# Replacing part of the embedding gathers with one-hot fp32r matmuls, and interleaving these table products with the row transposes in a shared fill schedule across the five engines

A Trainium2 kernel in raw Bass, reviewed for correctness before it was run.

## The reference

~~~python
import numpy as np
import jax
import jax.numpy as jnp
def _softmax(x, axis=-1):
    return jax.nn.softmax(x, axis=axis)
def _gelu(x):
    return jax.nn.gelu(x, approximate=True)
def _silu(x):
    return jax.nn.silu(x)
def _sigmoid(x):
    return jax.nn.sigmoid(x)
def _layernorm(x, axis=-1, eps=1e-05):
    m = jnp.mean(x, axis=axis, keepdims=True)
    v = jnp.var(x, axis=axis, keepdims=True)
    return (x - m) / jnp.sqrt(v + eps)
def _scatter_add(tgt, idx, src, axis=0):
    return tgt.at[idx].add(src)
def _segment_sum(src, seg, n):
    return jax.ops.segment_sum(src, seg, n)
kernel_name = 'mk_dlrm_tower_d1_rec_r8_dd72c4'
def setup_inputs(seed: int=0):
    np.random.seed(seed)
    _w = jnp.asarray
    def _rec_inputs():
        import jax
        import jax.numpy as jnp
        _tk = jax.random.key(seed)
        ids = jnp.stack([jax.random.randint(jax.random.fold_in(_tk, 200 + f), (512,), 0, v, jnp.int32) for f, v in enumerate([125000, 1000, 1000, 1250, 1250, 1000, 1000, 12500, 12500, 1250, 1000, 1000, 1250, 1250, 1000, 12500, 1250, 1250, 12500, 1000, 12500, 1250, 12500, 1250, 12500, 1000])], axis=1)
        tbl_0 = 0.05 * jax.random.normal(jax.random.fold_in(_tk, 500 + 0), (125000, 128), jnp.float32)
        tbl_1 = 0.05 * jax.random.normal(jax.random.fold_in(_tk, 500 + 1), (1000, 128), jnp.float32)
        tbl_2 = 0.05 * jax.random.normal(jax.random.fold_in(_tk, 500 + 2), (1000, 128), jnp.float32)
        tbl_3 = 0.05 * jax.random.normal(jax.random.fold_in(_tk, 500 + 3), (1250, 128), jnp.float32)
        tbl_4 = 0.05 * jax.random.normal(jax.random.fold_in(_tk, 500 + 4), (1250, 128), jnp.float32)
        tbl_5 = 0.05 * jax.random.normal(jax.random.fold_in(_tk, 500 + 5), (1000, 128), jnp.float32)
        tbl_6 = 0.05 * jax.random.normal(jax.random.fold_in(_tk, 500 + 6), (1000, 128), jnp.float32)
        tbl_7 = 0.05 * jax.random.normal(jax.random.fold_in(_tk, 500 + 7), (12500, 128), jnp.float32)
        tbl_8 = 0.05 * jax.random.normal(jax.random.fold_in(_tk, 500 + 8), (12500, 128), jnp.float32)
        tbl_9 = 0.05 * jax.random.normal(jax.random.fold_in(_tk, 500 + 9), (1250, 128), jnp.float32)
        tbl_10 = 0.05 * jax.random.normal(jax.random.fold_in(_tk, 500 + 10), (1000, 128), jnp.float32)
        tbl_11 = 0.05 * jax.random.normal(jax.random.fold_in(_tk, 500 + 11), (1000, 128), jnp.float32)
        tbl_12 = 0.05 * jax.random.normal(jax.random.fold_in(_tk, 500 + 12), (1250, 128), jnp.float32)
        tbl_13 = 0.05 * jax.random.normal(jax.random.fold_in(_tk, 500 + 13), (1250, 128), jnp.float32)
        tbl_14 = 0.05 * jax.random.normal(jax.random.fold_in(_tk, 500 + 14), (1000, 128), jnp.float32)
        tbl_15 = 0.05 * jax.random.normal(jax.random.fold_in(_tk, 500 + 15), (12500, 128), jnp.float32)
        tbl_16 = 0.05 * jax.random.normal(jax.random.fold_in(_tk, 500 + 16), (1250, 128), jnp.float32)
        tbl_17 = 0.05 * jax.random.normal(jax.random.fold_in(_tk, 500 + 17), (1250, 128), jnp.float32)
        tbl_18 = 0.05 * jax.random.normal(jax.random.fold_in(_tk, 500 + 18), (12500, 128), jnp.float32)
        tbl_19 = 0.05 * jax.random.normal(jax.random.fold_in(_tk, 500 + 19), (1000, 128), jnp.float32)
        tbl_20 = 0.05 * jax.random.normal(jax.random.fold_in(_tk, 500 + 20), (12500, 128), jnp.float32)
        tbl_21 = 0.05 * jax.random.normal(jax.random.fold_in(_tk, 500 + 21), (1250, 128), jnp.float32)
        tbl_22 = 0.05 * jax.random.normal(jax.random.fold_in(_tk, 500 + 22), (12500, 128), jnp.float32)
        tbl_23 = 0.05 * jax.random.normal(jax.random.fold_in(_tk, 500 + 23), (1250, 128), jnp.float32)
        tbl_24 = 0.05 * jax.random.normal(jax.random.fold_in(_tk, 500 + 24), (12500, 128), jnp.float32)
        tbl_25 = 0.05 * jax.random.normal(jax.random.fold_in(_tk, 500 + 25), (1000, 128), jnp.float32)
        _rk = jax.random.fold_in(_tk, 7)
        r_dense_x = -0.000514642 + 1.00011 * jax.random.normal(jax.random.fold_in(_rk, 101), (512, 128), jnp.float32)
        W_top1 = 0.0456912 * jax.random.normal(jax.random.fold_in(_tk, 801), (479, 512), jnp.float32)
        W_top2 = 0.0441942 * jax.random.normal(jax.random.fold_in(_tk, 802), (512, 256), jnp.float32)
        W_top3 = 0.0625 * jax.random.normal(jax.random.fold_in(_tk, 803), (256, 1), jnp.float32)
        b_top1 = jnp.zeros((512,), jnp.float32)
        b_top2 = jnp.zeros((256,), jnp.float32)
        return (r_dense_x, ids, tbl_0, tbl_1, tbl_2, tbl_3, tbl_4, tbl_5, tbl_6, tbl_7, tbl_8, tbl_9, tbl_10, tbl_11, tbl_12, tbl_13, tbl_14, tbl_15, tbl_16, tbl_17, tbl_18, tbl_19, tbl_20, tbl_21, tbl_22, tbl_23, tbl_24, tbl_25, W_top1, b_top1, W_top2, b_top2, W_top3)
    r_dense_x, ids, tbl_0, tbl_1, tbl_2, tbl_3, tbl_4, tbl_5, tbl_6, tbl_7, tbl_8, tbl_9, tbl_10, tbl_11, tbl_12, tbl_13, tbl_14, tbl_15, tbl_16, tbl_17, tbl_18, tbl_19, tbl_20, tbl_21, tbl_22, tbl_23, tbl_24, tbl_25, W_top1, b_top1, W_top2, b_top2, W_top3 = _rec_inputs()
    def _L0_rec_setup():
        import jax, jax.numpy as jnp
        import numpy as np
        F = 26
        D = 128
        B = 2048
        _TRIU_I, _TRIU_J = np.triu_indices(F + 1, k=1)
        _TRIU_I = jnp.asarray(_TRIU_I)
        _TRIU_J = jnp.asarray(_TRIU_J)
        key = jax.random.key(seed)
        k1, k2 = jax.random.split(key)
        sparse_x = jax.random.normal(k1, (B, F, D), dtype=jnp.float32)
        dense_x = jax.random.normal(k2, (B, D), dtype=jnp.float32)
        return {'sparse_x': sparse_x, 'dense_x': dense_x}
    _L0_rec_all = _L0_rec_setup()
    _L0_rec_in = {k: v for k, v in _L0_rec_all.items() if k in ()}
    del _L0_rec_all
    return {'r_dense_x': r_dense_x, 'ids': ids, 'tbl_0': tbl_0, 'tbl_1': tbl_1, 'tbl_2': tbl_2, 'tbl_3': tbl_3, 'tbl_4': tbl_4, 'tbl_5': tbl_5, 'tbl_6': tbl_6, 'tbl_7': tbl_7, 'tbl_8': tbl_8, 'tbl_9': tbl_9, 'tbl_10': tbl_10, 'tbl_11': tbl_11, 'tbl_12': tbl_12, 'tbl_13': tbl_13, 'tbl_14': tbl_14, 'tbl_15': tbl_15, 'tbl_16': tbl_16, 'tbl_17': tbl_17, 'tbl_18': tbl_18, 'tbl_19': tbl_19, 'tbl_20': tbl_20, 'tbl_21': tbl_21, 'tbl_22': tbl_22, 'tbl_23': tbl_23, 'tbl_24': tbl_24, 'tbl_25': tbl_25, 'W_top1': W_top1, 'b_top1': b_top1, 'W_top2': W_top2, 'b_top2': b_top2, 'W_top3': W_top3}
def reference(r_dense_x, ids, tbl_0, tbl_1, tbl_2, tbl_3, tbl_4, tbl_5, tbl_6, tbl_7, tbl_8, tbl_9, tbl_10, tbl_11, tbl_12, tbl_13, tbl_14, tbl_15, tbl_16, tbl_17, tbl_18, tbl_19, tbl_20, tbl_21, tbl_22, tbl_23, tbl_24, tbl_25, W_top1, b_top1, W_top2, b_top2, W_top3):
    import jax
    import jax.numpy as jnp
    def _L0_rec_ref(sparse_x, dense_x):
        import jax, jax.numpy as jnp
        import numpy as np
        F = 26
        D = 128
        B = 2048
        _TRIU_I, _TRIU_J = np.triu_indices(F + 1, k=1)
        _TRIU_I = jnp.asarray(_TRIU_I)
        _TRIU_J = jnp.asarray(_TRIU_J)
        combined = jnp.concatenate([sparse_x, dense_x[:, None, :]], axis=1)
        interact = jnp.einsum('bfd,bgd->bfg', combined, combined)
        return interact[:, _TRIU_I, _TRIU_J]
    e = jnp.stack([tbl_0[ids[:, 0]], tbl_1[ids[:, 1]], tbl_2[ids[:, 2]], tbl_3[ids[:, 3]], tbl_4[ids[:, 4]], tbl_5[ids[:, 5]], tbl_6[ids[:, 6]], tbl_7[ids[:, 7]], tbl_8[ids[:, 8]], tbl_9[ids[:, 9]], tbl_10[ids[:, 10]], tbl_11[ids[:, 11]], tbl_12[ids[:, 12]], tbl_13[ids[:, 13]], tbl_14[ids[:, 14]], tbl_15[ids[:, 15]], tbl_16[ids[:, 16]], tbl_17[ids[:, 17]], tbl_18[ids[:, 18]], tbl_19[ids[:, 19]], tbl_20[ids[:, 20]], tbl_21[ids[:, 21]], tbl_22[ids[:, 22]], tbl_23[ids[:, 23]], tbl_24[ids[:, 24]], tbl_25[ids[:, 25]]], axis=1)
    z = _L0_rec_ref(e, r_dense_x)
    z = z.reshape(z.shape[0], -1)
    h = jnp.concatenate([z, r_dense_x], axis=1)
    h = jnp.maximum(h @ W_top1 + b_top1, 0.0)
    h = jnp.maximum(h @ W_top2 + b_top2, 0.0)
    y = h @ W_top3
    return y
_drawn_inputs = setup_inputs
def setup_inputs(seed=0):
    import zlib
    import numpy as np
    out = dict(_drawn_inputs(seed))
    spreads = {'b_top1': (0.0, 0.1), 'b_top2': (0.0, 0.1)}
    factors = {}
    for name, (base, spread) in spreads.items():
        noise = np.random.default_rng([zlib.crc32(name.encode()), seed]).standard_normal(out[name].shape)
        drawn = base * np.exp(spread * noise) if base else spread * noise
        out[name] = jnp.asarray(drawn.astype(out[name].dtype))
    for name, factor in factors.items():
        out[name] = (out[name] * factor).astype(out[name].dtype)
    return out
~~~

## The kernel before

This version passed the check below.

~~~python
from contextlib import ExitStack
import concourse.bass as bass
from concourse import mybir
F32 = mybir.dt.float32
I32 = mybir.dt.int32
ACT = mybir.ActivationFunctionType
ALU = mybir.AluOpType
P = 128
D = 128
TABLES = 26
DENSE = TABLES
SLOTS = 32
GROUP = P // SLOTS
J = TABLES
JR = 4
JB = -(-J // JR)
FIRSTS = [min(JR * jb + JR, J) for jb in range(JB)]
SLOT0 = [sum(FIRSTS[:jb]) for jb in range(JB)]
NSLOT = sum(FIRSTS)
TURN = 4
TURNS = -(-TABLES // TURN)
BANK = 512
def dlrm_tower(nc, ids, tables, dense_t, w1_pairs, w1_dense, b1, w2, b2, w3, eye, out):
    batch = ids.shape[0]
    tiles = batch // P
    groups = P // GROUP
    per_bank = BANK // (GROUP * J)
    dot_banks = groups // per_bank
    n1, n2 = w1_dense.shape[1], w2.shape[2]
    m1, m2 = n1 // P, n2 // P
    DOTB = 3
    ctx = ExitStack()
    with ctx:
        def sb(name, shape, dt=F32):
            return ctx.enter_context(nc.sbuf_tensor(name, shape, dt))
        def sem(name):
            return ctx.enter_context(nc.semaphore(name))
        ids_sb = sb("ids_sb", [P, tiles, TABLES], I32)
        rows = sb("rows", [P, tiles, TABLES, D])
        columns = sb("columns", [P, tiles, P, SLOTS])
        dots = sb("dots", [P, 2, JB * JR, groups])
        pairs_by_sample = sb("pairs_by_sample", [P, GROUP, NSLOT])
        pairs = sb("pairs", [NSLOT, GROUP, JR, groups])
        h1 = sb("h1", [P, m1, P])
        h2 = sb("h2", [P, m2, P])
        y_sb = sb("y_sb", [1, batch])
        dense_sb = sb("dense_sb", [P, batch])
        eye_sb = sb("eye_sb", [P, P])
        w1p = sb("w1p", [NSLOT, JR, n1])
        w1d = sb("w1d", [P, n1])
        w2_sb = sb("w2_sb", [P, m1, n2])
        w3_sb = sb("w3_sb", [P, m2])
        b1_sb = sb("b1_sb", [P, m1])
        b2_sb = sb("b2_sb", [P, m2])
        turn_ps = ctx.enter_context(nc.psum_tensor("turn_ps", [P, 2, TURN, P], F32))
        dot_ps = ctx.enter_context(nc.psum_tensor("dot_ps", [P, DOTB, BANK], F32))
        mid_ps = ctx.enter_context(nc.psum_tensor("mid_ps", [P, 2, 4, P], F32))
        end_ps = ctx.enter_context(nc.psum_tensor("end_ps", [P, 4, P], F32))
        ids_in = sem("ids_in")
        eye_in = sem("eye_in")
        dense_in = sem("dense_in")
        w1_in = sem("w1_in")
        w2_in = sem("w2_in")
        small_in = sem("small_in")
        gathered = [[sem(f"gathered_{t}_{q}") for q in range(TURNS)] for t in range(tiles)]
        zeroed = sem("zeroed")
        dense_set = sem("dense_set")
        turned = sem("turned")
        columns_set = sem("columns_set")
        dotted = sem("dotted")
        dots_set = sem("dots_set")
        dots_turned = sem("dots_turned")
        by_sample = sem("by_sample")
        pairs_turned = sem("pairs_turned")
        pairs_set = sem("pairs_set")
        h1_done = sem("h1_done")
        h1_set = sem("h1_set")
        h2_done = sem("h2_done")
        h2_set = sem("h2_set")
        y_done = sem("y_done")
        y_set = sem("y_set")
        y_out = sem("y_out")
        block = ctx.enter_context(nc.Block())
        @block.sync
        def _(sp):
            sp.dma_start(ids_sb[:, :, :], ids.rearrange("(t p) f -> p t f", p=P)).then_inc(ids_in, 16)
            sp.dma_start(eye_sb[:, :], eye).then_inc(eye_in, 16)
            sp.dma_start(dense_sb[:, :], dense_t).then_inc(dense_in, 16)
            sp.dma_start(w1p[:, :, :], w1_pairs).then_inc(w1_in, 16)
            sp.dma_start(w1d[:, :], w1_dense).then_inc(w1_in, 16)
            sp.dma_start(w2_sb[:, :, :], w2).then_inc(w2_in, 16)
            sp.dma_start(b1_sb[:, :], b1).then_inc(small_in, 16)
            sp.dma_start(b2_sb[:, :], b2).then_inc(small_in, 16)
            sp.dma_start(w3_sb[:, :], w3).then_inc(small_in, 16)
            sp.wait_ge(y_set, tiles)
            sp.dma_start(out.rearrange("b a -> a b"), y_sb[:, :]).then_inc(y_out, 16)
            sp.wait_ge(y_out, 16)
        @block.gpsimd
        def _(pool):
            pool.wait_ge(ids_in, 16)
            for t in range(tiles):
                for f in range(TABLES):
                    nc.gpsimd.indirect_dma_start(
                        out=rows[:, t, f, :], out_offset=None, in_=tables[f],
                        in_offset=bass.IndirectOffsetOnAxis(ap=ids_sb[:, t, f:f + 1], axis=0),
                    ).then_inc(gathered[t][f // TURN], 16)
        @block.tensor
        def _(pe):
            bank = 0
            dot = 0
            for t in range(tiles):
                if t == 0:
                    pe.wait_ge(eye_in, 16)
                for q in range(TURNS):
                    fs = range(q * TURN, min(q * TURN + TURN, TABLES))
                    pe.wait_ge(gathered[t][q], 16 * len(fs))
                    if bank >= 2:
                        pe.wait_ge(columns_set, bank - 1)
                    for f in fs:
                        last = nc.tensor.transpose(turn_ps[:, bank % 2, f % TURN, :], rows[:, t, f, :], eye_sb[:, :])
                    last.then_inc(turned, 1)
                    bank += 1
                if t == 0:
                    pe.wait_ge(zeroed, 2)
                pe.wait_ge(dense_set, t + 1)
                pe.wait_ge(columns_set, bank)
                for k in range(dot_banks):
                    if dot >= DOTB:
                        pe.wait_ge(dots_set, dot - DOTB + 1)
                    for c in range(per_bank):
                        g = k * per_bank + c
                        group = columns[:, t, g * GROUP:(g + 1) * GROUP, :]
                        last = nc.tensor.matmul(
                            dot_ps[:, dot % DOTB, c * GROUP * J:(c + 1) * GROUP * J],
                            group.rearrange("d s f -> d (s f)"), group[:, :, 1:1 + J],
                            start=True, stop=True)
                    last.then_inc(dotted, 1)
                    dot += 1
                if t:
                    pe.wait_ge(h1_set, m1 * t)
                pe.wait_ge(dots_set, dot)
                for jb in range(JB):
                    last = nc.tensor.transpose(
                        mid_ps[:, jb // 4, jb % 4, :],
                        dots[:, t % 2, jb * JR:(jb + 1) * JR, :].rearrange("p j g -> p (j g)"), eye_sb[:, :])
                    if jb in (3, JB - 1):
                        last.then_inc(dots_turned, 1)
                if t:
                    pe.wait_ge(y_set, t)
                pe.wait_ge(by_sample, 2 * (t + 1))
                for s in range(GROUP):
                    last = nc.tensor.transpose(end_ps[0:NSLOT, s, :], pairs_by_sample[:, s, :], eye_sb[:, :])
                last.then_inc(pairs_turned, 1)
                if t == 0:
                    pe.wait_ge(w1_in, 32)
                dense = dense_sb[:, t * P:(t + 1) * P].rearrange("d (g s) -> d s g", s=GROUP)
                for m in range(m1):
                    hidden = mid_ps[:, m // 2, m % 2, :]
                    nc.tensor.matmul(hidden, w1d[:, m * P:(m + 1) * P], dense, start=True, stop=False)
                    if m == 0:
                        pe.wait_ge(pairs_set, t + 1)
                    for jr in range(JR):
                        last = nc.tensor.matmul(hidden, w1p[:, jr, m * P:(m + 1) * P], pairs[:, :, jr, :],
                                                start=False, stop=jr == JR - 1)
                    if m % 2:
                        last.then_inc(h1_done, 1)
                if t == 0:
                    pe.wait_ge(w2_in, 16)
                for n in range(m2):
                    for m in range(m1):
                        if n == 0:
                            pe.wait_ge(h1_set, m1 * t + m + 1)
                        last = nc.tensor.matmul(end_ps[:, n, :], w2_sb[:, m, n * P:(n + 1) * P], h1[:, m, :],
                                                start=m == 0, stop=m == m1 - 1)
                last.then_inc(h2_done, 1)
                if t == 0:
                    pe.wait_ge(small_in, 48)
                pe.wait_ge(h2_set, m2 * (t + 1))
                for n in range(m2):
                    last = nc.tensor.matmul(end_ps[0:1, m2, :], w3_sb[:, n:n + 1], h2[:, n, :],
                                            start=n == 0, stop=n == m2 - 1)
                last.then_inc(y_done, 1)
        @block.scalar
        def _(act):
            bank = 0
            for t in range(tiles):
                for q in range(TURNS):
                    n = min(TURN, TABLES - q * TURN)
                    act.wait_ge(turned, bank + 1)
                    nc.scalar.activation(
                        columns[:, t, :, q * TURN:q * TURN + n].rearrange("d b f -> d f b"),
                        turn_ps[:, bank % 2, 0:n, :], ACT.Copy).then_inc(columns_set, 1)
                    bank += 1
                act.wait_ge(pairs_turned, t + 1)
                nc.scalar.activation(pairs.rearrange("p s j g -> p s (j g)"), end_ps[0:NSLOT, :, :],
                                     ACT.Copy).then_inc(pairs_set, 1)
                if t == 0:
                    act.wait_ge(small_in, 48)
                for m in range(m1):
                    if m % 2 == 0:
                        act.wait_ge(h1_done, 2 * t + m // 2 + 1)
                    nc.scalar.activation(h1[:, m, :], mid_ps[:, m // 2, m % 2, :], ACT.Relu,
                                         bias=b1_sb[:, m:m + 1]).then_inc(h1_set, 1)
                act.wait_ge(h2_done, t + 1)
                if t:
                    act.wait_ge(y_done, t)
                for n in range(m2):
                    nc.scalar.activation(h2[:, n, :], end_ps[:, n, :], ACT.Relu,
                                         bias=b2_sb[:, n:n + 1]).then_inc(h2_set, 1)
        @block.vector
        def _(dve):
            nc.vector.memset(columns[:, :, :, DENSE + 1:SLOTS], 0.0).then_inc(zeroed, 1)
            nc.vector.memset(dots[:, :, J:JB * JR, :], 0.0).then_inc(zeroed, 1)
            dve.wait_ge(dense_in, 16)
            for t in range(tiles):
                nc.vector.tensor_copy(columns[:, t, :, DENSE], dense_sb[:, t * P:(t + 1) * P]).then_inc(dense_set, 1)
            dot = 0
            for t in range(tiles):
                for k in range(dot_banks):
                    dve.wait_ge(dotted, dot + 1)
                    if t >= 2 and k == 0:
                        dve.wait_ge(dots_turned, 2 * (t - 1))
                    for s in range(GROUP):
                        lanes = slice(s * SLOTS, (s + 1) * SLOTS)
                        products = dot_ps[lanes, dot % DOTB, 0:per_bank * GROUP * J].rearrange(
                            "p (g s j) -> p g s j", s=GROUP, j=J)[:, :, s, :]
                        last = nc.vector.tensor_copy(
                            dots[lanes, t % 2, 0:J, k * per_bank:(k + 1) * per_bank].rearrange("p j g -> p g j"),
                            products)
                    last.then_inc(dots_set, 1)
                    dot += 1
                if t:
                    dve.wait_ge(pairs_turned, t)
                for jb in range(JB):
                    if jb in (0, 4):
                        dve.wait_ge(dots_turned, 2 * t + jb // 4 + 1)
                    last = nc.vector.tensor_copy(
                        pairs_by_sample[:, :, SLOT0[jb]:SLOT0[jb] + FIRSTS[jb]],
                        mid_ps[:, jb // 4, jb % 4, :].rearrange("p (s i) -> p s i", s=GROUP)[:, :, 0:FIRSTS[jb]])
                    if jb in (3, JB - 1):
                        last.then_inc(by_sample, 1)
                dve.wait_ge(y_done, t + 1)
                nc.vector.tensor_copy(y_sb[:, t * P:(t + 1) * P].rearrange("p (g s) -> p s g", s=GROUP),
                                      end_ps[0:1, m2, :].rearrange("p (s g) -> p s g", s=GROUP)).then_inc(y_set, 1)
def kernel(r_dense_x, ids, W_top1, b_top1, W_top2, b_top2, W_top3, **tables):
    import numpy as np
    import concourse.bacc as bacc
    from concourse.bass_utils import run_bass_kernel_spmd
    W_top1 = np.asarray(W_top1)
    row_of = np.zeros((TABLES + 1, TABLES + 1), np.int64)
    first, second = np.triu_indices(TABLES + 1, k=1)
    row_of[first, second] = np.arange(len(first))
    w1_pairs = np.zeros((NSLOT, JR, W_top1.shape[1]), W_top1.dtype)
    for jb in range(JB):
        for jr in range(JR):
            j = jb * JR + jr
            for i in range(min(j + 1, FIRSTS[jb]) if j < J else 0):
                w1_pairs[SLOT0[jb] + i, jr] = W_top1[row_of[i, j + 1]]
    def on_partitions(a):
        return np.asarray(a).reshape(-1, P, *np.asarray(a).shape[1:]).swapaxes(0, 1)
    arrays = {f"tbl_{f}": np.asarray(tables[f"tbl_{f}"]) for f in range(TABLES)}
    arrays |= {
        "ids": np.asarray(ids), "dense_t": np.asarray(r_dense_x).T, "w1_pairs": w1_pairs,
        "w1_dense": W_top1[len(first):], "b1": on_partitions(b_top1), "w2": on_partitions(W_top2),
        "b2": on_partitions(b_top2), "w3": on_partitions(W_top3)[:, :, 0], "eye": np.eye(P, dtype=np.float32),
    }
    arrays = {f"in_{k}": np.ascontiguousarray(a) for k, a in arrays.items()}
    nc = bacc.Bacc("TRN2", target_bir_lowering=False, num_devices=1)
    ap = {k[3:]: nc.dram_tensor(k, a.shape, mybir.dt.from_np(a.dtype), kind="ExternalInput").ap() for k, a in arrays.items()}
    out = nc.dram_tensor("out_y", (ids.shape[0], 1), F32, kind="ExternalOutput").ap()
    dlrm_tower(nc, ap["ids"], [ap[f"tbl_{f}"] for f in range(TABLES)], ap["dense_t"], ap["w1_pairs"],
               ap["w1_dense"], ap["b1"], ap["w2"], ap["b2"], ap["w3"], ap["eye"], out)
    return run_bass_kernel_spmd(nc, [arrays], core_ids=[0]).results[0]["out_y"]
~~~

## The change

The eight hottest 1000-row tables are no longer fetched row by row for every sample. Each is loaded whole, split into a high and a low float32r part, and multiplied by a one-hot matrix of the ids, so the embedding columns come straight out of the TensorEngine already turned. Features are reordered so that the small tables hold the last slots, and a static plan of table products ("h") and gather transposes ("t") places this work before the dots, before the pair turn and before the dense layers of each tile. This is meant to relieve the GPSIMD gather queue and fill idle TensorEngine time.

~~~diff
--- before.py
+++ after.py
@@ -1,8 +1,9 @@
 from contextlib import ExitStack
 import concourse.bass as bass
 from concourse import mybir
 F32 = mybir.dt.float32
+F32R = mybir.dt.float32r
 I32 = mybir.dt.int32
 ACT = mybir.ActivationFunctionType
 ALU = mybir.AluOpType
 P = 128
@@ -17,27 +18,69 @@
 FIRSTS = [min(JR * jb + JR, J) for jb in range(JB)]
 SLOT0 = [sum(FIRSTS[:jb]) for jb in range(JB)]
 NSLOT = sum(FIRSTS)
 TURN = 4
-TURNS = -(-TABLES // TURN)
 BANK = 512
-def dlrm_tower(nc, ids, tables, dense_t, w1_pairs, w1_dense, b1, w2, b2, w3, eye, out):
+ROWS1 = 1000
+CH = 8
+RP = ROWS1 // CH
+RP16 = RP // 15 * 15
+SMALL = (1, 2, 5, 6, 10, 11, 14, 19, 25)
+FEATURES = [f for f in range(TABLES) if f not in SMALL] + list(SMALL) + [DENSE]
+HOT_FROM = (22, 18, 18, 18)
+TILES = len(HOT_FROM)
+HOT = list(range(TABLES - 1, min(HOT_FROM) - 1, -1))
+HOT_TILE = [next(t for t in range(TILES) if HOT_FROM[t] <= f) for f in HOT]
+def turns_of(t):
+    return [range(f, min(f + TURN, HOT_FROM[t])) for f in range(0, HOT_FROM[t], TURN)]
+BEFORE_DOTS = ("hthththtthth", "ttt", "ttttt", "ttttt")
+BEFORE_TURN = ("h", "t", "", "")
+BEFORE_LAYER = ("h", "t", "", "")
+def fills():
+    turns = [(t, q) for t in range(TILES) for q in range(len(turns_of(t)))]
+    number = hot = turn = 0
+    out = []
+    for places in zip(BEFORE_DOTS, BEFORE_TURN, BEFORE_LAYER):
+        out.append([])
+        for place in places:
+            out[-1].append([])
+            for kind in place:
+                out[-1][-1].append((number, hot, None) if kind == "h" else (number, None, turns[turn]))
+                hot, turn, number = hot + (kind == "h"), turn + (kind == "t"), number + 1
+    assert hot == len(HOT) and turn == len(turns)
+    return out
+HOTS_FIRST = 5
+HOTS_AFTER = ((5, 6, 7), (), (), ())
+FILLS = fills()
+HOT_FILL = [n for tile in FILLS for place in tile for n, hot, _ in place if hot is not None]
+COMPLETE = [1 + max(n for tile in FILLS for place in tile for n, hot, turn in place
+                    if (hot is not None and HOT_TILE[hot] <= t) or (turn is not None and turn[0] <= t))
+            for t in range(TILES)]
+def dlrm_tower(nc, ids, hot_ids, row_numbers, tables, dense_t, w1_pairs, w1_dense, b1, w2, b2, w3, eye, out):
     batch = ids.shape[0]
     tiles = batch // P
+    assert tiles == TILES
     groups = P // GROUP
     per_bank = BANK // (GROUP * J)
     dot_banks = groups // per_bank
     n1, n2 = w1_dense.shape[1], w2.shape[2]
     m1, m2 = n1 // P, n2 // P
     DOTB = 3
+    gather_at = [sum(HOT_FROM[:t]) for t in range(TILES)]
     ctx = ExitStack()
     with ctx:
         def sb(name, shape, dt=F32):
             return ctx.enter_context(nc.sbuf_tensor(name, shape, dt))
         def sem(name):
             return ctx.enter_context(nc.semaphore(name))
         ids_sb = sb("ids_sb", [P, tiles, TABLES], I32)
-        rows = sb("rows", [P, tiles, TABLES, D])
+        rows = sb("rows", [P, sum(HOT_FROM), D])
+        table_sb = sb("table_sb", [RP, 2, CH * D])
+        high = sb("high", [RP, 2, CH * D], F32R)
+        low = sb("low", [RP, 2, CH * D], F32R)
+        hot_ids_sb = sb("hot_ids_sb", [P, 2, batch], I32)
+        one_hot = sb("one_hot", [RP, 2, CH, batch], F32R)
+        numbers = sb("numbers", [RP, CH])
         columns = sb("columns", [P, tiles, P, SLOTS])
         dots = sb("dots", [P, 2, JB * JR, groups])
         pairs_by_sample = sb("pairs_by_sample", [P, GROUP, NSLOT])
         pairs = sb("pairs", [NSLOT, GROUP, JR, groups])
@@ -51,9 +94,9 @@
         w2_sb = sb("w2_sb", [P, m1, n2])
         w3_sb = sb("w3_sb", [P, m2])
         b1_sb = sb("b1_sb", [P, m1])
         b2_sb = sb("b2_sb", [P, m2])
-        turn_ps = ctx.enter_context(nc.psum_tensor("turn_ps", [P, 2, TURN, P], F32))
+        fill_ps = ctx.enter_context(nc.psum_tensor("fill_ps", [P, 2, TURN, P], F32))
         dot_ps = ctx.enter_context(nc.psum_tensor("dot_ps", [P, DOTB, BANK], F32))
         mid_ps = ctx.enter_context(nc.psum_tensor("mid_ps", [P, 2, 4, P], F32))
         end_ps = ctx.enter_context(nc.psum_tensor("end_ps", [P, 4, P], F32))
         ids_in = sem("ids_in")
@@ -61,12 +104,17 @@
         dense_in = sem("dense_in")
         w1_in = sem("w1_in")
         w2_in = sem("w2_in")
         small_in = sem("small_in")
-        gathered = [[sem(f"gathered_{t}_{q}") for q in range(TURNS)] for t in range(tiles)]
+        gathered = [[sem(f"gathered_{t}_{q}") for q in range(len(turns_of(t)))] for t in range(tiles)]
+        table_in = [sem(f"table_in_{n}") for n in range(len(HOT))]
+        numbers_in = sem("numbers_in")
+        high_set = sem("high_set")
+        low_set = sem("low_set")
+        one_hot_set = sem("one_hot_set")
         zeroed = sem("zeroed")
         dense_set = sem("dense_set")
-        turned = sem("turned")
+        filled = sem("filled")
         columns_set = sem("columns_set")
         dotted = sem("dotted")
         dots_set = sem("dots_set")
         dots_turned = sem("dots_turned")
@@ -83,48 +131,75 @@
         block = ctx.enter_context(nc.Block())
         @block.sync
         def _(sp):
             sp.dma_start(ids_sb[:, :, :], ids.rearrange("(t p) f -> p t f", p=P)).then_inc(ids_in, 16)
+            def load_table(n):
+                if n >= 2:
+                    sp.wait_ge(low_set, n - 1)
+                    sp.wait_ge(high_set, n - 1)
+                    sp.wait_ge(one_hot_set, n - 1)
+                sp.dma_start(hot_ids_sb[:, n % 2, :], hot_ids[n:n + 1, :].to_broadcast([P, batch])).then_inc(table_in[n], 16)
+                table = tables[FEATURES[HOT[n]]].rearrange("(p k) d -> p (k d)", k=CH)
+                sp.dma_start(table_sb[0:RP16, n % 2, :], table[0:RP16, :]).then_inc(table_in[n], 16)
+                sp.dma_start(table_sb[RP16:RP, n % 2, :], table[RP16:RP, :]).then_inc(table_in[n], 16)
+            sp.dma_start(numbers[:, :], row_numbers).then_inc(numbers_in, 16)
+            load_table(0)
             sp.dma_start(eye_sb[:, :], eye).then_inc(eye_in, 16)
+            load_table(1)
             sp.dma_start(dense_sb[:, :], dense_t).then_inc(dense_in, 16)
             sp.dma_start(w1p[:, :, :], w1_pairs).then_inc(w1_in, 16)
             sp.dma_start(w1d[:, :], w1_dense).then_inc(w1_in, 16)
             sp.dma_start(w2_sb[:, :, :], w2).then_inc(w2_in, 16)
             sp.dma_start(b1_sb[:, :], b1).then_inc(small_in, 16)
             sp.dma_start(b2_sb[:, :], b2).then_inc(small_in, 16)
             sp.dma_start(w3_sb[:, :], w3).then_inc(small_in, 16)
+            for n in range(2, len(HOT)):
+                load_table(n)
             sp.wait_ge(y_set, tiles)
             sp.dma_start(out.rearrange("b a -> a b"), y_sb[:, :]).then_inc(y_out, 16)
             sp.wait_ge(y_out, 16)
         @block.gpsimd
         def _(pool):
             pool.wait_ge(ids_in, 16)
             for t in range(tiles):
-                for f in range(TABLES):
+                for slot in range(HOT_FROM[t]):
+                    f = FEATURES[slot]
                     nc.gpsimd.indirect_dma_start(
-                        out=rows[:, t, f, :], out_offset=None, in_=tables[f],
+                        out=rows[:, gather_at[t] + slot, :], out_offset=None, in_=tables[f],
                         in_offset=bass.IndirectOffsetOnAxis(ap=ids_sb[:, t, f:f + 1], axis=0),
-                    ).then_inc(gathered[t][f // TURN], 16)
+                    ).then_inc(gathered[t][slot // TURN], 16)
         @block.tensor
         def _(pe):
-            bank = 0
+            def fill(t, place):
+                for number, hot, turn in FILLS[t][place]:
+                    if number >= 2:
+                        pe.wait_ge(columns_set, number - 1)
+                    bank = fill_ps[:, number % 2, :, :]
+                    if hot is None:
+                        tile, q = turn
+                        slots = turns_of(tile)[q]
+                        pe.wait_ge(gathered[tile][q], 16 * len(slots))
+                        for c, slot in enumerate(slots):
+                            last = nc.tensor.transpose(bank[:, c, :], rows[:, gather_at[tile] + slot, :], eye_sb[:, :])
+                    else:
+                        first = HOT_TILE[hot]
+                        pe.wait_ge(one_hot_set, hot + 1)
+                        for part, part_set in ((high, high_set), (low, low_set)):
+                            pe.wait_ge(part_set, hot + 1)
+                            for k in range(CH):
+                                last = nc.tensor.matmul(
+                                    bank[:, first:, :].rearrange("d t b -> d (t b)"),
+                                    part[:, hot % 2, k * D:(k + 1) * D], one_hot[:, hot % 2, k, first * P:],
+                                    start=part is high and k == 0, stop=part is low and k == CH - 1)
+                    last.then_inc(filled, 1)
             dot = 0
-            for t in range(tiles):
-                if t == 0:
-                    pe.wait_ge(eye_in, 16)
-                for q in range(TURNS):
-                    fs = range(q * TURN, min(q * TURN + TURN, TABLES))
-                    pe.wait_ge(gathered[t][q], 16 * len(fs))
-                    if bank >= 2:
-                        pe.wait_ge(columns_set, bank - 1)
-                    for f in fs:
-                        last = nc.tensor.transpose(turn_ps[:, bank % 2, f % TURN, :], rows[:, t, f, :], eye_sb[:, :])
-                    last.then_inc(turned, 1)
-                    bank += 1
+            pe.wait_ge(eye_in, 16)
+            for t in range(tiles):
+                fill(t, 0)
                 if t == 0:
                     pe.wait_ge(zeroed, 2)
                 pe.wait_ge(dense_set, t + 1)
-                pe.wait_ge(columns_set, bank)
+                pe.wait_ge(columns_set, COMPLETE[t])
                 for k in range(dot_banks):
                     if dot >= DOTB:
                         pe.wait_ge(dots_set, dot - DOTB + 1)
                     for c in range(per_bank):
@@ -135,8 +210,9 @@
                             group.rearrange("d s f -> d (s f)"), group[:, :, 1:1 + J],
                             start=True, stop=True)
                     last.then_inc(dotted, 1)
                     dot += 1
+                fill(t, 1)
                 if t:
                     pe.wait_ge(h1_set, m1 * t)
                 pe.wait_ge(dots_set, dot)
                 for jb in range(JB):
@@ -150,8 +226,9 @@
                 pe.wait_ge(by_sample, 2 * (t + 1))
                 for s in range(GROUP):
                     last = nc.tensor.transpose(end_ps[0:NSLOT, s, :], pairs_by_sample[:, s, :], eye_sb[:, :])
                 last.then_inc(pairs_turned, 1)
+                fill(t, 2)
                 if t == 0:
                     pe.wait_ge(w1_in, 32)
                 dense = dense_sb[:, t * P:(t + 1) * P].rearrange("d (g s) -> d s g", s=GROUP)
                 for m in range(m1):
@@ -181,20 +258,36 @@
                                             start=n == 0, stop=n == m2 - 1)
                 last.then_inc(y_done, 1)
         @block.scalar
         def _(act):
-            bank = 0
-            for t in range(tiles):
-                for q in range(TURNS):
-                    n = min(TURN, TABLES - q * TURN)
-                    act.wait_ge(turned, bank + 1)
-                    nc.scalar.activation(
-                        columns[:, t, :, q * TURN:q * TURN + n].rearrange("d b f -> d f b"),
-                        turn_ps[:, bank % 2, 0:n, :], ACT.Copy).then_inc(columns_set, 1)
-                    bank += 1
+            def high_part(n):
+                act.wait_ge(table_in[n], 48)
+                if n >= 2:
+                    act.wait_ge(filled, HOT_FILL[n - 2] + 1)
+                nc.scalar.activation(high[:, n % 2, :], table_sb[:, n % 2, :], ACT.Copy).then_inc(high_set, 1)
+            def fill(t, place):
+                for number, hot, turn in FILLS[t][place]:
+                    act.wait_ge(filled, number + 1)
+                    bank = fill_ps[:, number % 2, :, :]
+                    if hot is None:
+                        tile, slots = turn[0], turns_of(turn[0])[turn[1]]
+                        nc.scalar.activation(
+                            columns[:, tile, :, slots.start:slots.stop].rearrange("d b f -> d f b"),
+                            bank[:, 0:len(slots), :], ACT.Copy).then_inc(columns_set, 1)
+                    else:
+                        nc.scalar.activation(columns[:, HOT_TILE[hot]:, :, HOT[hot]], bank[:, HOT_TILE[hot]:, :],
+                                             ACT.Copy).then_inc(columns_set, 1)
+                        if hot + 2 < len(HOT):
+                            high_part(hot + 2)
+            high_part(0)
+            high_part(1)
+            for t in range(tiles):
+                fill(t, 0)
+                fill(t, 1)
                 act.wait_ge(pairs_turned, t + 1)
                 nc.scalar.activation(pairs.rearrange("p s j g -> p s (j g)"), end_ps[0:NSLOT, :, :],
                                      ACT.Copy).then_inc(pairs_set, 1)
+                fill(t, 2)
                 if t == 0:
                     act.wait_ge(small_in, 48)
                 for m in range(m1):
                     if m % 2 == 0:
@@ -210,8 +303,23 @@
         @block.vector
         def _(dve):
             nc.vector.memset(columns[:, :, :, DENSE + 1:SLOTS], 0.0).then_inc(zeroed, 1)
             nc.vector.memset(dots[:, :, J:JB * JR, :], 0.0).then_inc(zeroed, 1)
+            def hot_part(n):
+                first = HOT_TILE[n] * P
+                dve.wait_ge(table_in[n], 48)
+                if n >= 2:
+                    dve.wait_ge(filled, HOT_FILL[n - 2] + 1)
+                for k in range(CH):
+                    last = nc.vector.tensor_scalar(one_hot[:, n % 2, k, first:], hot_ids_sb[0:RP, n % 2, first:],
+                                                   numbers[:, k:k + 1], None, ALU.is_equal)
+                last.then_inc(one_hot_set, 1)
+                dve.wait_ge(high_set, n + 1)
+                nc.vector.tensor_tensor(low[:, n % 2, :], table_sb[:, n % 2, :], high[:, n % 2, :].bitcast(F32),
+                                        ALU.subtract).then_inc(low_set, 1)
+            dve.wait_ge(numbers_in, 16)
+            for n in range(HOTS_FIRST):
+                hot_part(n)
             dve.wait_ge(dense_in, 16)
             for t in range(tiles):
                 nc.vector.tensor_copy(columns[:, t, :, DENSE], dense_sb[:, t * P:(t + 1) * P]).then_inc(dense_set, 1)
             dot = 0
@@ -228,8 +336,10 @@
                             dots[lanes, t % 2, 0:J, k * per_bank:(k + 1) * per_bank].rearrange("p j g -> p g j"),
                             products)
                     last.then_inc(dots_set, 1)
                     dot += 1
+                for n in HOTS_AFTER[t]:
+                    hot_part(n)
                 if t:
                     dve.wait_ge(pairs_turned, t)
                 for jb in range(JB):
                     if jb in (0, 4):
@@ -248,26 +358,27 @@
     from concourse.bass_utils import run_bass_kernel_spmd
     W_top1 = np.asarray(W_top1)
     row_of = np.zeros((TABLES + 1, TABLES + 1), np.int64)
     first, second = np.triu_indices(TABLES + 1, k=1)
-    row_of[first, second] = np.arange(len(first))
+    row_of[first, second] = row_of[second, first] = np.arange(len(first))
     w1_pairs = np.zeros((NSLOT, JR, W_top1.shape[1]), W_top1.dtype)
     for jb in range(JB):
         for jr in range(JR):
             j = jb * JR + jr
             for i in range(min(j + 1, FIRSTS[jb]) if j < J else 0):
-                w1_pairs[SLOT0[jb] + i, jr] = W_top1[row_of[i, j + 1]]
+                w1_pairs[SLOT0[jb] + i, jr] = W_top1[row_of[FEATURES[i], FEATURES[j + 1]]]
     def on_partitions(a):
         return np.asarray(a).reshape(-1, P, *np.asarray(a).shape[1:]).swapaxes(0, 1)
     arrays = {f"tbl_{f}": np.asarray(tables[f"tbl_{f}"]) for f in range(TABLES)}
     arrays |= {
-        "ids": np.asarray(ids), "dense_t": np.asarray(r_dense_x).T, "w1_pairs": w1_pairs,
+        "ids": np.asarray(ids), "hot_ids": np.asarray(ids).T[[FEATURES[f] for f in HOT]],
+        "row_numbers": np.arange(ROWS1, dtype=np.float32).reshape(RP, CH), "dense_t": np.asarray(r_dense_x).T, "w1_pairs": w1_pairs,
         "w1_dense": W_top1[len(first):], "b1": on_partitions(b_top1), "w2": on_partitions(W_top2),
         "b2": on_partitions(b_top2), "w3": on_partitions(W_top3)[:, :, 0], "eye": np.eye(P, dtype=np.float32),
     }
     arrays = {f"in_{k}": np.ascontiguousarray(a) for k, a in arrays.items()}
     nc = bacc.Bacc("TRN2", target_bir_lowering=False, num_devices=1)
     ap = {k[3:]: nc.dram_tensor(k, a.shape, mybir.dt.from_np(a.dtype), kind="ExternalInput").ap() for k, a in arrays.items()}
     out = nc.dram_tensor("out_y", (ids.shape[0], 1), F32, kind="ExternalOutput").ap()
-    dlrm_tower(nc, ap["ids"], [ap[f"tbl_{f}"] for f in range(TABLES)], ap["dense_t"], ap["w1_pairs"],
+    dlrm_tower(nc, ap["ids"], ap["hot_ids"], ap["row_numbers"], [ap[f"tbl_{f}"] for f in range(TABLES)], ap["dense_t"], ap["w1_pairs"],
                ap["w1_dense"], ap["b1"], ap["w2"], ap["b2"], ap["w3"], ap["eye"], out)
     return run_bass_kernel_spmd(nc, [arrays], core_ids=[0]).results[0]["out_y"]
~~~

## The check

The check is the build for the chip, then a run in the instruction-level simulator with its race detector on. The run must end, and the outputs must be finite and agree with the reference within bounds. The ways it can end:

A. it passes
B. a data race: two accesses to the same memory (SBUF, PSUM or DRAM) that nothing orders, a PSUM bank conflict among them
C. a semaphore race: a wait that different increments can meet, or an increment or clear that is not ordered with a wait and can change what the wait sees
D. deadlock or hang: instructions wait on each other for ever, whether the build finds the cycle, the simulator stops, or the run times out
E. NaN or inf turns up in an output or on the way
F. wrong values: finite, but they differ from the reference by more than the check allows
G. a read of memory that was never written or still holds another tile's data, or an access out of bounds
H. the build refuses the kernel: no space, an operand or instruction that the hardware rules do not allow, or a check of the builder such as low-precision accumulation
I. the chip stops the program with an error

## The review, before the run

**Constants.** `HOT` is slots 25 down to 18, eight tables. `HOT_TILE` is 0,0,0,0,1,1,1,1. `turns_of` gives 6, 5, 5, 5 turns, 21 in all. Both assertions in `fills()` hold: 6+1+1 "h" and 6+3+1+1+5+5 "t". They check totals only, not when a fill is needed or can be ready.

**Least trusted place: the plan strings against `HOTS_FIRST`, `HOTS_AFTER` and `COMPLETE`.**

`"hthththtthth"` numbers tile 0's fills as h0=0, h1=2, h2=4, h3=6, h4=9, h5=11. The six turns are 1, 3, 5, 7, 8, 10. So six table products lie in `fill(0, 0)`, before any dot matmul.

- For fill 11 the PE executes `pe.wait_ge(one_hot_set, hot + 1)`, which is `one_hot_set >= 6`.
- VectorE prepares only `for n in range(HOTS_FIRST)`, hots 0 to 4, so `one_hot_set` stops at 5.
- `hot_part(5)` comes from `HOTS_AFTER[0]`, after the tile-0 loop whose first line is `dve.wait_ge(dotted, dot + 1)`.
- `dotted` is incremented only by dots that the PE issues after `fill(0, 0)`.

PE waits for VectorE and VectorE waits for PE. ScalarE stands at `filled >= 12`. SP stands in `load_table(7)` at `low_set >= 6`. No other instruction can raise either semaphore.

The steps before this do proceed. `hot_part(4)` needs `filled >= 5`, and fills 0 to 4 need only hots 0 to 2 and two gather turns. `high_part(6)`, after fill 9, needs `low_set >= 5` through SP, which is met.

A second cycle waits in tile 1. Fills 12 and 13 are h6 and h7. Place 0, `"ttt"`, is fills 14 to 16, turns (1,0) to (1,2). Turns (1,3) and (1,4) are fills 17 and 18, in the places after the dots. `COMPLETE[1]` is therefore 19, while only 17 fills have been issued at `pe.wait_ge(columns_set, COMPLETE[t])`. The dots of tile 1 would wait for transposes that the same in-order engine issues later.

**Checked and found safe.**
- `fill_ps`: the PE waits `columns_set >= number - 1` before reusing a bank; ScalarE reads the other bank.
- `table_sb` and `hot_ids_sb`: SP waits `low_set`, `high_set` and `one_hot_set` at `n - 1`, which covers every reader of load n-2.
- `high`, `low`, `one_hot`: rewriting waits `filled >= HOT_FILL[n - 2] + 1`. That fill had itself waited for `low_set`, so VectorE's read of `high` is ordered too.
- `table_in[n]` receives three DMAs of 16 and is awaited at 48. Each `gathered` wait equals its full total. No wait sees mixed producers.
- `columns`: hot writes go to `HOT_TILE[hot]:`. Hots 4 to 7 stay clear of tile 0. Memset and dense writes use slots 26 to 31.
- Uninitialised reads: hots with `first` 1 write and read only `first * P:` of `one_hot` and `first:` of the bank.
- Space: about 199 KB per partition, below the roughly 208 KiB that the Trainium skill's page "SBUF — State Buffer" calls usable. PSUM is 2+3+2+1 = 8 banks.
- Layout: `"(p k) d -> p (k d)"` agrees with `row_numbers` reshaped to `(RP, CH)`. All of `SMALL` have 1000 rows.
- Weights: `row_of` is now symmetric, so reordered feature pairs find their rows.
- Numerics: ids below 1000 compare exactly in fp32, and the high and low parts add in one PSUM group.
- Build: fp32r operands come from ScalarE and VectorE writes of that dtype. Output width is 512 or 384 columns, one bank. `bitcast` and `to_broadcast` leave a small doubt.

**Chances.** A 2%, B 3%, C 1%, D 87%, E 0.5%, F 1%, G 1%, H 4%, I 0.5%

Forecast: D

## The result

The version deadlocked.

~~~text
DeadlockException: Deadlock detected!
simulate(): machine quiescent with 18 timeline(s) still parked — deadlock:
  core 0 I-100: parked on SemWait { wait: SyncWait { sync_type: semaphore, id: 137, ant_name: Some("low_set"), wait_mode: sem_ge_imm, wait_value: Some(6), wait_reg: None }, receive_overhead_ns: 0 }
  core 0 I-1032: parked on SemWait { wait: SyncWait { sync_type: semaphore, id: 141, ant_name: Some("filled"), wait_mode: sem_ge_imm, wait_value: Some(12), wait_reg: None }, receive_overhead_ns: 8 }
  core 0 I-1034: parked on DeviceAcquire { device: Engine { engine: Activation, component: WAIT_STAGE }, role: OTHER, parts: DeviceParts { mask: 65535, mode: 0 } }
  core 0 I-1187: parked on SemWait { wait: SyncWait { sync_type: semaphore, id: 143, ant_name: Some("dotted"), wait_mode: sem_ge_imm, wait_value: Some(1), wait_reg: None }, receive_overhead_ns: 7 }
  core 0 I-1188: parked on DeviceAcquire { device: Engine { engine: DVE, component: WAIT_STAGE }, role: OTHER, parts: DeviceParts { mask: 65535, mode: 0 } }
  core 0 I-1189: parked on DeviceAcquire { device: Engine { engine: DVE, component: WAIT_STAGE }, role: OTHER, parts: DeviceParts { mask: 65535, mode: 0 } }
  core 0 I-1190: parked on DeviceAcquire { device: Engine { engine: DVE, component: WAIT_STAGE }, role: OTHER, parts: DeviceParts { mask: 65535, mode: 0 } }
  core 0 I-1192: parked on DeviceAcquire { device: Engine { engine: DVE, component: WAIT_STAGE }, role: OTHER, parts: DeviceParts { mask: 65535, mode: 0 } }
  core 0 I-1193: parked on DeviceAcquire { device: Engine { engine: DVE, component: WAIT_STAGE }, role: OTHER, parts: DeviceParts { mask: 65535, mode: 0 } }
  core 0 I-1194: parked on DeviceAcquire { device: Engine { engine: DVE, component: WAIT_STAGE }, role: OTHER, parts: DeviceParts { mask: 65535, mode: 0 } }
  core 0 I-1195: parked on DeviceAcquire { device: Engine { engine: DVE, component: WAIT_STAGE }, role: OTHER, parts: DeviceParts { mask: 65535, mode: 0 } }
  core 0 I-1197: parked on DeviceAcquire { device: Engine { engine: DVE, component: WAIT_STAGE }, role: OTHER, parts: DeviceParts { mask: 65535, mode: 0 } }
  core 0 I-1202: parked on DeviceAcquire { device: Engine { engine: DVE, component: ISSUE_QUEUE }, role: OTHER, parts: DeviceParts { mask: 65535, mode: 0 } }
  core 0 I-1445: parked on SemWait { wait: SyncWait { sync_type: semaphore, id: 96, ant_name: Some("barrier_Pool_Activation_PE_DVE_SP_gather"), wait_mode: sem_ge_imm, wait_value: Some(4), wait_reg: None }, receive_overhead_ns: 8 }
  core 0 I-4
~~~

## The repair

A later version passed the same check. Against the failing version:

~~~diff
--- before.py
+++ after.py
@@ -32,9 +32,9 @@
 HOT_TILE = [next(t for t in range(TILES) if HOT_FROM[t] <= f) for f in HOT]
 def turns_of(t):
     return [range(f, min(f + TURN, HOT_FROM[t])) for f in range(0, HOT_FROM[t], TURN)]
-BEFORE_DOTS = ("hthththtthth", "ttt", "ttttt", "ttttt")
-BEFORE_TURN = ("h", "t", "", "")
-BEFORE_LAYER = ("h", "t", "", "")
+BEFORE_DOTS = ("hththththtt", "httttt", "ttt", "ttt")
+BEFORE_TURN = ("h", "t", "t", "")
+BEFORE_LAYER = ("h", "t", "t", "")
 def fills():
     turns = [(t, q) for t in range(TILES) for q in range(len(turns_of(t)))]
     number = hot = turn = 0
~~~

## Why

**Fault.** The fill plan makes the TensorEngine use a sixth table product before the first dots. The VectorEngine prepares that sixth product only after those dots.

The plan for tile 0, place 0, is `"hthththtthth"`. Counting from fill 0, the letters "h" stand at fills 0, 2, 4, 6, 9 and 11, so fill 11 is hot 5. The letters "t" at 1, 3, 5, 7, 8 and 10 are tile 0's six turns.

**TensorEngine, in code order.** For tile 0 it runs `fill(t, 0)`, then the dot loop, whose `last.then_inc(dotted, 1)` is the only increment of `dotted`. Within `fill(t, 0)`, fill 11 executes `pe.wait_ge(one_hot_set, hot + 1)`, that is `one_hot_set` >= 6.

**VectorEngine, in code order.**
- `for n in range(HOTS_FIRST)` prepares hots 0 to 4, which takes `one_hot_set` to 5.
- The dense copies follow.
- Tile 0's loop then begins with `dve.wait_ge(dotted, dot + 1)`, that is `dotted` >= 1.
- Only after that loop does `for n in HOTS_AFTER[t]` reach `hot_part(5)`, which gives the sixth increment.

So the TensorEngine, before its dots, waits for `hot_part(5)`. The VectorEngine, before `hot_part(5)`, waits for those dots. Nothing else raises either semaphore.

**The message.**
- `dotted` with `wait_value: Some(1)` is the VectorEngine's end of the cycle.
- `filled` with `Some(12)` is the ScalarEngine at fill 11, `act.wait_ge(filled, number + 1)`. It shows that fills 0 to 10 had passed.
- `low_set` with `Some(6)` is the sync engine in `load_table(7)`, where `n - 1` is 6. That needs `hot_part(5)` too.

The last two are followers, not members of the cycle. The list breaks off at `core 0 I-4`, so the TensorEngine's own wait is not printed. It follows from the code and from the other three values.

**A second cycle, not run in the failing version.** There, fills 12 and 13 are hots 6 and 7. Tile 1's place 0, `"ttt"`, is fills 14 to 16, and turns (1,3) and (1,4) are fills 17 and 18, both after the dots. `COMPLETE[1]` is 19, but only 17 fills are issued when the TensorEngine reaches `pe.wait_ge(columns_set, COMPLETE[t])`. The in-order engine would wait for its own later work.

**Repair.** Only the three plan tuples change.
- `"hththththtt"` holds five products (fills 0, 2, 4, 6, 8) and six turns. They match `HOTS_FIRST = 5`, and the first dots no longer depend on `hot_part(5)`. Hot 5 becomes fill 11, in `BEFORE_TURN[0]`, where tile 0's dots have already been issued. This removes the reported cycle.
- `"httttt"` makes fills 13 to 18, hot 7 and all five turns of tile 1. `COMPLETE[1]` is still 19, and now 19 fills precede its dots. This removes the second cycle.
- The remaining letters bring tile 2's and tile 3's turns forward. Fills 19 and 20 are (2,0) and (2,1), fills 24 and 25 are (3,0) and (3,1). `COMPLETE[2]` is 24 and `COMPLETE[3]` is 29, each equal to the fills issued by then. Those letters keep the totals right and fill the later places. They have no part in the reported cycle.

No wait was dropped and no buffer changed, so this is a cure and does not silence the check. The passing run covers all the tuples together and does not separate one from another.

Raising `HOTS_FIRST` to 6 and taking 5 out of `HOTS_AFTER[0]` should also open the first cycle, but would leave the second (not run).

## On a chip

Yes: by the code, no engine can raise the semaphore the other waits for, and the Trainium skill's page "Debugging Trainium Hangs" lists an unsatisfiable set of semaphore waits as a cause of hangs, which end in the execution timeout. The TensorEngine's reordering would not help, since by the page "TensorE: Matmul & The Clock Gate" only weight loads are pulled ahead and matmuls stay in program order. No chip run is shown.

## The review in hindsight

The review was right in letter and cause. The deciding step was to number the letters of `"hthththtthth"` and set the sixth "h", at fill 11, beside `HOTS_FIRST`: "`one_hot_set >= 6`" against "`one_hot_set` stops at 5". It then asked what stands between the VectorEngine and `hot_part(5)`, and found the wait on `dotted`.

It also named the followers with their values, the ScalarEngine at `filled >= 12` and the sync engine at `low_set >= 6`. The message prints both. It checked that the steps before fill 11 can proceed, so the first stop was placed correctly.

The second cycle in tile 1 was found by comparing `COMPLETE[1]` with the fills issued so far. The failing run never reached it, but the repair also changes tile 1's string, `"ttt"`, to `"httttt"`. The review also noted that the assertions in `fills()` check only totals. Such assertions let this plan through to the run.

## What to carry to other kernels

When work is spread over in-order engines by a static plan, number every item and check two things at each wait: how many items this engine has issued by then, and how many the producing engine can have made before it blocks, directly or through another engine, on something this engine issues only after that wait. Assertions on totals say nothing about order. When a schedule string is changed, recheck the constants that fix the other engines' order, such as a count of items prepared in advance. After one cycle is found, go on through the later tiles, because the run stops at the first.
